# A change to a kernel

A Trainium2 kernel in Tile. Each change is traced through the code before it is run; then its result is given, and at the end why.

## The inputs

From the reference program:

~~~python
kernel_name = 'mk_hybrid_d1_jaxref_r8_71bbf6'
~~~

The reference program's inputs, by name, type and shape:

~~~text
L0_attn_a_in_features: float32 [8, 512, 128]
L0_attn_a_w_q: float32 [1024, 128]
L0_attn_a_w_k: float32 [1024, 128]
L0_attn_a_w_v: float32 [1024, 128]
L0_attn_a_w_o: float32 [128, 1024]
L0_attn_b_Wq: float32 [16, 128, 64]
L0_attn_b_Wk: float32 [16, 128, 64]
L0_attn_b_Wv: float32 [16, 128, 64]
L0_attn_b_Wo: float32 [1024, 128]
L0_attn_b_gamma: float32 [128]
L0_attn_b_beta: float32 [128]
L0_ffn_Win: float32 [128, 64]
L0_ffn_bin_: float32 [64]
L0_ffn_W1: float32 [64, 16]
L0_ffn_b1: float32 [64, 16]
L0_ffn_W2: float32 [64, 16]
L0_ffn_b2: float32 [64]
L0_ffn_Wout: float32 [64, 128]
L0_ffn_bout: float32 [128]
~~~

## The kernel

This version passes the check below.

~~~python
from contextlib import ExitStack
import concourse.bass as bass
import concourse.tile as tile
from concourse import act_sets
from concourse import mybir
from concourse.masks import make_identity
from concourse._compat import with_exitstack
FP = mybir.dt.float32
HP = mybir.dt.float16
BF = mybir.dt.bfloat16
AF = mybir.ActivationFunctionType
ALU = mybir.AluOpType
AX = mybir.AxisListType
PSUM = bass.MemoryType.PSUM
NEG = -1.0e30
BIG = 3.0e38
ACT_SET = [t.name for t in act_sets.SETS].index("natural_log_exp_and_others")
TCOPTS = dict(schedule_with_timeline_sim=True)
WS = 64.0
SIDE_PER = 1
A_WAIT = 8
W_LN = 3
W_Y = 2
W_T = 2
T_POST = 20
T_PREB = 20
T_PREA = 36
T_PREV = 40
W_V = 3
W_P = 4
QKB = 4
G1_HEAD = 6
G1_RATE = 2
T_PREB0 = 34
LEAD = 20
HI = "p"
LAG = 2
MS = 16.0
@with_exitstack
def block_kernel(
    ctx: ExitStack,
    tc: tile.TileContext,
    x: bass.AP,
    a_wq: bass.AP,
    a_wk: bass.AP,
    a_wv: bass.AP,
    a_wo: bass.AP,
    b_wq: bass.AP,
    b_wk: bass.AP,
    b_wv: bass.AP,
    b_wo: bass.AP,
    gamma: bass.AP,
    beta: bass.AP,
    f_win: bass.AP,
    f_bin: bass.AP,
    f_w1: bass.AP,
    f_b1: bass.AP,
    f_w2: bass.AP,
    f_b2: bass.AP,
    f_wout: bass.AP,
    f_bout: bass.AP,
    out: bass.AP,
):
    nc = tc.nc
    B, S, D = x.shape
    H, _, E = b_wq.shape
    NCH = S // 128
    NP = H // 2
    INNER = f_w1.shape[1]
    M = f_win.shape[1]
    HK = INNER // 2
    NB = NCH * (NCH + 1) // 2
    OFF = [128 * (i * (i + 1) // 2) for i in range(NCH)]
    TOT = NB * 128
    const = ctx.enter_context(tc.tile_pool(name="const", bufs=1))
    psS = ctx.enter_context(tc.tile_pool(name="psS", bufs=3, space=PSUM))
    psM = ctx.enter_context(tc.tile_pool(name="psM", bufs=2, space=PSUM))
    psO = ctx.enter_context(tc.tile_pool(name="psO", bufs=1, space=PSUM))
    psF = ctx.enter_context(tc.tile_pool(name="psF", bufs=1, space=PSUM))
    psY = ctx.enter_context(tc.tile_pool(name="psY", bufs=1, space=PSUM))
    xpool = ctx.enter_context(tc.tile_pool(name="x", bufs=1))
    xs = {}
    def load(b):
        xs[b] = xpool.tile([128, NCH, D], FP, name=f"x{b}", tag=f"x_{b % 3}")
        nc.sync.dma_start(out=xs[b], in_=x[b].rearrange("(c p) d -> p c d", p=128))
    load(0)
    nc.scalar.add_instruction(
        mybir.InstLoadActFuncSet(
            name=nc.get_next_instruction_name(), act_func_set_id=ACT_SET, ins=[], outs=[]
        )
    )
    ident = const.tile([128, 128], FP, name="ident")
    make_identity(nc, ident)
    maskf = const.tile([128, 128], FP, name="maskf")
    nc.gpsimd.memset(maskf, 0.0)
    nc.gpsimd.affine_select(
        maskf, maskf, pattern=[[-1, 128]], compare_op=ALU.is_ge, fill=NEG, base=0,
        channel_multiplier=1,
    )
    mask = const.tile([128, S], BF, name="mask")
    nc.vector.memset(mask[:, : S - 128], 0.0)
    nc.vector.tensor_copy(mask[:, S - 128 :], maskf)
    MH = const.tile([128, D], HP, name="MH")
    ML = const.tile([128, D], HP, name="ML")
    GH = const.tile([128, D], HP, name="GH")
    GL = const.tile([128, D], HP, name="GL")
    wq = [const.tile([128, H * E], HP, name=f"wq{i}") for i in range(2)]
    wk = [const.tile([128, H * E], HP, name=f"wk{i}") for i in range(2)]
    wv = [const.tile([128, H * E], HP, name=f"wv{i}") for i in range(2)]
    wo = const.tile([128, NP, D], FP, name="wo")
    win2 = const.tile([128, 2, M], FP, name="win2")
    w1p = const.tile([128, HK], FP, name="w1p")
    b1p = const.tile([128, HK], FP, name="b1p")
    w2p = const.tile([128, HK], FP, name="w2p")
    b2p = const.tile([128, 1], FP, name="b2p")
    binp = const.tile([128, 1], FP, name="binp")
    wout2 = const.tile([128, D], FP, name="wout2")
    bout3 = const.tile([3, NCH, D], HP, name="bout3")
    ones3 = const.tile([3, 128], HP, name="ones3")
    nc.vector.memset(ones3, 1.0)
    gammab = const.tile([128, D], FP, name="gammab")
    betab = const.tile([128, D], FP, name="betab")
    sm = ctx.enter_context(tc.tile_pool(name="sm", bufs=4))
    yp = ctx.enter_context(tc.tile_pool(name="yp", bufs=2))
    ytp = ctx.enter_context(tc.tile_pool(name="ytp", bufs=2))
    qkp = ctx.enter_context(tc.tile_pool(name="qk", bufs=2))
    ppool = ctx.enter_context(tc.tile_pool(name="pp", bufs=3))
    fp_ = ctx.enter_context(tc.tile_pool(name="ffn", bufs=2))
    def flat(t):
        return t.rearrange("p a b -> p (a b)")
    def wait(n):
        for _ in range(n):
            yield
    def ln_stats(src, eps):
        st = sm.tile([128, NCH, 6], FP, name="st")
        mv = sm.tile([128, NCH, 2], FP, name="mv", bufs=6)
        rs = sm.tile([128, NCH], FP, name="rs", bufs=6)
        ve = sm.tile([128, NCH], FP, name="ve")
        nw = sm.tile([128, NCH], FP, name="nw")
        for c in range(NCH):
            nc.vector.bn_stats(st[:, c, :], src[:, c, :])
        for c in range(NCH):
            nc.vector.bn_aggr(mv[:, c, :], st[:, c, :])
        nc.vector.tensor_scalar(ve, mv[:, :, 1], eps, None, ALU.add)
        nc.scalar.activation(rs, ve, AF.Ln)
        nc.scalar.activation(rs, rs, AF.Exp, scale=-0.5)
        yield from wait(W_LN)
        nc.vector.tensor_tensor(nw, rs, rs, ALU.mult)
        nc.vector.tensor_tensor(nw, nw, ve, ALU.mult)
        nc.vector.tensor_scalar(nw, nw, -0.5, 1.5, ALU.mult, ALU.add)
        nc.vector.tensor_tensor(rs, rs, nw, ALU.mult)
        return mv, rs
    def layernorm(src, dst, eps):
        mv, rs = yield from ln_stats(src, eps)
        for c in range(NCH):
            nc.vector.tensor_scalar(
                dst[:, c, :], src[:, c, :], mv[:, c, 0:1], rs[:, c : c + 1], ALU.subtract, ALU.mult
            )
        yield from wait(W_Y)
    def transposed(y):
        p = psM.tile([128, 512], FP, name="yT", tag="psM")
        for c in range(NCH):
            nc.tensor.transpose(p[:, c * 128 : c * 128 + 128], y[:, c, :], ident)
        return p
    def split(dst_hi, dst_lo, p):
        nc.scalar.copy(dst_hi, p)
        nc.vector.tensor_tensor(dst_lo, p, dst_hi, ALU.subtract)
    def softmax(scores, scale, den):
        pt = ppool.tile([128, TOT], FP, name="P")
        nmx = sm.tile([128, NCH], FP, name="nmx")
        for i in reversed(range(NCH)):
            w = 128 * (i + 1)
            ps = psS.tile([128, 512], FP, name="ps", tag="psS")
            scores(ps, i, w)
            seg = pt[:, OFF[i] : OFF[i] + w]
            nc.vector.tensor_tensor_reduce(
                out=seg, in0=ps[:, :w], in1=mask[:, S - w :], scale=-scale, scalar=BIG,
                op0=ALU.add, op1=ALU.min, accum_out=nmx[:, i : i + 1],
            )
            nc.scalar.activation(
                seg, seg, AF.Exp, bias=nmx[:, i : i + 1], scale=-1.0,
                accum_out=None if den is None else den[:, i : i + 1],
            )
            yield
        phl = phlp.tile([128, 2, TOT], HP, name="phl")
        k = cnt[0] % len(HI)
        cnt[0] += 1
        if HI[k] == "a":
            nc.scalar.copy(phl[:, 0, :], pt)
        elif HI[k] == "v":
            nc.vector.tensor_copy(phl[:, 0, :], pt)
        else:
            nc.gpsimd.tensor_scalar(phl[:, 0, :], pt, 1.0, 0.0, ALU.mult, ALU.add)
        nc.gpsimd.tensor_tensor(phl[:, 1, :], pt, phl[:, 0, :], ALU.subtract)
        if den is None:
            pT = ptp.tile([128, 2 * NB, 128], HP, name="pT")
        else:
            pT = ptp.tile([128, 2 * NB, 128], HP, name="pTa", bufs=1)
        nc.sync.dma_start(pT, phl.rearrange("p a b -> p (a b)"), transpose=True)
        return pT
    def ffn(xb, dst):
        y = yp.tile([128, NCH, D], FP, name="yf", tag="y")
        yield from layernorm(xb, y, 1e-5)
        p = transposed(y)
        yT = ytp.tile([128, S], FP, name="yfT", bufs=1)
        nc.scalar.copy(yT, p)
        yield from wait(W_T)
        s = psF.tile([128, 512], FP, name="sf", tag="psF")
        nc.tensor.matmul(s, flat(win2), yT, start=True, stop=True)
        g = fp_.tile([128, S], FP, name="g", bufs=1)
        for k in range(HK):
            r = fp_.tile([128, S], FP, name="r")
            nc.scalar.activation(r, s, AF.Relu, bias=b1p[:, k : k + 1], scale=w1p[:, k : k + 1])
            if k == 0:
                nc.vector.tensor_scalar(g, r, w2p[:, 0:1], b2p[:, 0:1], ALU.mult, ALU.add)
            else:
                nc.vector.scalar_tensor_tensor(g, r, w2p[:, k : k + 1], g, ALU.mult, ALU.add)
            yield
        po = psF.tile([128, 512], FP, name="fo", tag="psF")
        for c in range(NCH):
            nc.tensor.matmul(
                po[:, c * 128 : c * 128 + 128], g[:, c * 128 : c * 128 + 128], wout2,
                start=(c == 0), stop=False, skip_group_check=True,
            )
        nc.tensor.matmul(
            po, ones3, bout3.rearrange("k a b -> k (a b)"), start=False, stop=True, skip_group_check=True
        )
        nc.vector.tensor_tensor(flat(dst), po, flat(xb), ALU.add)
        yield
    state = {}
    cnt = [0]
    x2s = {}
    a_done = set()
    def pre_a(b):
        if b + 1 < B and b > 0:
            load(b + 1)
        y = yp.tile([128, NCH, D], FP, name="ya", tag="y")
        yield from layernorm(xs[b], y, 1e-5)
        p = transposed(y)
        yh = ytp.tile([128, S], HP, name="yaH", tag="yH", bufs=1)
        yl = ytp.tile([128, S], HP, name="yaL", tag="yL", bufs=1)
        split(yh, yl, p)
        yield from wait(W_T)
        pq = psM.tile([128, 512], FP, name="pq", tag="psM")
        for k, (w, m) in enumerate(((MH, yh), (MH, yl), (ML, yh))):
            nc.tensor.matmul(pq, w, m, start=(k == 0), stop=(k == 2))
        qh = qkp.tile([128, S], HP, name="qaH", bufs=1)
        ql = qkp.tile([128, S], HP, name="qaL", bufs=1)
        split(qh, ql, pq)
        yield from wait(W_T)
        pv = psM.tile([128, 512], FP, name="pv", tag="psM")
        for c in range(NCH):
            sl = slice(c * 128, c * 128 + 128)
            for k, (w, m) in enumerate(((yh, GH), (yl, GH), (yh, GL))):
                nc.tensor.matmul(pv[:, sl], w[:, sl], m, start=(k == 0), stop=(k == 2))
        vh = ytp.tile([128, S], HP, name="vaH", bufs=1)
        vl = ytp.tile([128, S], HP, name="vaL", bufs=1)
        split(vh, vl, pv)
        yield from wait(W_T)
        def scores(ps, i, w):
            sl = slice(i * 128, i * 128 + 128)
            for k, (a, m) in enumerate(((qh, yh), (ql, yh), (qh, yl))):
                nc.tensor.matmul(ps[:, :w], a[:, sl], m[:, :w], start=(k == 0), stop=(k == 2))
        den = sm.tile([128, NCH], FP, name="den")
        pT = yield from softmax(scores, 1.0 / (32.0 * MS), den)
        rd = sm.tile([128, NCH], FP, name="rd")
        nc.vector.tensor_scalar(rd, den, WS, None, ALU.mult)
        nc.vector.reciprocal(rd, rd)
        yield from wait(A_WAIT)
        po = psO.tile([128, 512], FP, name="poa", tag="psO")
        for i in range(NCH):
            n = 3 * (i + 1)
            k = 0
            for j in range(i + 1):
                blk = OFF[i] // 128 + j
                for hl, v in ((0, vh), (0, vl), (1, vh)):
                    nc.tensor.matmul(
                        po[:, i * 128 : i * 128 + 128], pT[:, hl * NB + blk, :],
                        v[:, j * 128 : j * 128 + 128], start=(k == 0), stop=(k == n - 1),
                    )
                    k += 1
        x1 = xpool.tile([128, NCH, D], FP, name=f"x1_{b}", tag="x1")
        for i in range(NCH):
            nc.vector.scalar_tensor_tensor(
                x1[:, i, :], po[:, i * 128 : i * 128 + 128], rd[:, i : i + 1], xs[b][:, i, :],
                ALU.mult, ALU.add,
            )
        yield
        x2s[b] = xpool.tile([128, NCH, D], FP, name=f"x2_{b}", tag=f"x2_{b % 3}")
        yield from ffn(x1, x2s[b])
        a_done.add(b)
    def pre_b(b):
        while b not in a_done:
            yield
        x2 = x2s[b]
        yb = yp.tile([128, NCH, D], FP, name="yb", tag="yb", bufs=2)
        yield from layernorm(x2, yb, 1e-5)
        p = transposed(yb)
        yh = ytp.tile([128, S], HP, name="ybH", tag="ybH")
        yl = ytp.tile([128, S], HP, name="ybL", tag="ybL")
        split(yh, yl, p)
        yield from wait(W_T)
        state[b] = [x2, yb, yh, yl]
    def pre_v(b):
        while b not in state:
            yield
        yh, yl = state[b][2:]
        VH = vpool.tile([128, NCH, H, E + 1], HP, name="VH")
        VL = vpool.tile([128, NCH, H, E], HP, name="VL")
        nc.gpsimd.memset(VH[:, :, :, E : E + 1], WS)
        state[b] += [VH, VL]
        for c in range(NCH):
            for g in range(2):
                sl = slice(c * 128, c * 128 + 128)
                gs = slice(g * 512, g * 512 + 512)
                pv = psM.tile([128, 512], FP, name="pvb", tag="psM")
                for k, (a, m) in enumerate(((yh, wv[0]), (yl, wv[0]), (yh, wv[1]))):
                    nc.tensor.matmul(pv, a[:, sl], m[:, gs], start=(k == 0), stop=(k == 2))
                hs = slice(g * 8, g * 8 + 8)
                split(VH[:, c, hs, :E], VL[:, c, hs, :], pv.rearrange("p (h e) -> p h e", e=E))
                yield from wait(W_V)
    def proj(b, p):
        while b not in state:
            yield
        yh, yl = state[b][2:4]
        ws = slice(p * 128, p * 128 + 128)
        hl = {}
        for nm, w in (("q", wq), ("k", wk)):
            hi = qkp.tile([128, S], HP, name=f"{nm}H", bufs=2 if nm == "q" else QKB)
            lo = qkp.tile([128, S], HP, name=f"{nm}L", bufs=2 if nm == "k" else QKB)
            pq = psM.tile([128, 512], FP, name=f"p{nm}", tag="psM")
            for k, (a, m) in enumerate(((w[0], yh), (w[0], yl), (w[1], yh))):
                nc.tensor.matmul(pq, a[:, ws], m, start=(k == 0), stop=(k == 2))
            split(hi, lo, pq)
            hl[nm] = (hi, lo)
            if nm == "q":
                yield from wait(W_P)
        qH, qL = hl["q"]
        kH, kL = hl["k"]
        QA = qkp.tile([128, 2, S], HP, name="QA", bufs=QKB)
        KA = qkp.tile([128, 2, S], HP, name="KA", bufs=QKB)
        for h in range(2):
            r = slice(64 * h, 64 * h + 64)
            nc.sync.dma_start(out=QA[0:64, h], in_=qH[r])
            nc.sync.dma_start(out=QA[64:128, h], in_=qH[r])
            nc.sync.dma_start(out=KA[0:64, h], in_=kH[r])
            nc.sync.dma_start(out=KA[64:128, h], in_=kL[r])
        pend[(b, p)] = (QA, KA, qL, kH)
    def soft(b, p):
        QA, KA, qL, kH = pend.pop((b, p))
        pTs = []
        for h in range(2):
            r = slice(64 * h, 64 * h + 64)
            def scores(ps, i, w):
                sl = slice(i * 128, i * 128 + 128)
                nc.tensor.matmul(ps[:, :w], QA[:, h, sl], KA[:, h, :w], start=True, stop=False)
                nc.tensor.matmul(ps[:, :w], qL[r, sl], kH[r, :w], start=False, stop=True)
            pTs.append((yield from softmax(scores, 1.0 / (8.0 * WS * WS), None)))
        pend2[(b, p)] = pTs
    def apply(b, p):
        if p == 0:
            pys[b] = psY.tile([128, 512], FP, name="py", tag="psY")
        py = pys[b]
        VH, VL = state[b][4:]
        pTs = pend2.pop((b, p))
        on = otp.tile([128, NCH, 2 * E], FP, name="on")
        for h in range(2):
            po = psO.tile([128, NCH, E + 1], FP, name="pob", tag="psO")
            hd = 2 * p + h
            for i in range(NCH):
                for j in range(i + 1):
                    blk = OFF[i] // 128 + j
                    nc.tensor.matmul(
                        po[:, i, :], pTs[h][:, blk, :], VH[:, j, hd, :], start=(j == 0), stop=False
                    )
                    nc.tensor.matmul(
                        po[:, i, :E], pTs[h][:, blk, :], VL[:, j, hd, :], start=False, stop=False
                    )
                    nc.tensor.matmul(
                        po[:, i, :], pTs[h][:, NB + blk, :], VH[:, j, hd, :], start=False, stop=(j == i)
                    )
                yield
            rd = sm.tile([128, NCH], FP, name="rdb")
            nc.vector.reciprocal(rd, po[:, :, E])
            nc.vector.tensor_tensor(
                on[:, :, h * E : h * E + E], po[:, :, :E],
                rd.unsqueeze(2).to_broadcast([128, NCH, E]), ALU.mult,
            )
        pt = transposed(on)
        oT = otp.tile([128, S], FP, name="oT")
        nc.scalar.copy(oT, pt)
        yield
        for c in range(NCH):
            sl = slice(c * 128, c * 128 + 128)
            nc.tensor.matmul(
                py[:, sl], oT[:, sl], wo[:, p, :], start=(p == 0 and c == 0), stop=(p == NP - 1),
                skip_group_check=True,
            )
        if p == NP - 1:
            z = yp.tile([128, NCH, D], FP, name="z", tag="z", bufs=1)
            nc.vector.tensor_tensor(flat(z), py, flat(state[b][1]), ALU.add)
            zs[b] = z
    def post(b):
        x2 = x2s[b]
        z = zs[b]
        nc.gpsimd.tensor_tensor(x2, x2, betab.unsqueeze(1).to_broadcast([128, NCH, D]), ALU.add)
        mv, rs = yield from ln_stats(z, 1e-3)
        x3 = xpool.tile([128, NCH, D], FP, name=f"x3_{b}", tag="x3")
        for c in range(NCH):
            nc.vector.scalar_tensor_tensor(
                z[:, c, :], z[:, c, :], mv[:, c, 0:1], gammab, ALU.subtract, ALU.mult
            )
        for c in range(NCH):
            nc.vector.scalar_tensor_tensor(
                x3[:, c, :], z[:, c, :], rs[:, c : c + 1], x2[:, c, :], ALU.mult, ALU.add
            )
        yield
        yield from ffn(x3, x3)
        nc.sync.dma_start(out=out[b].rearrange("(c p) d -> p c d", p=128), in_=x3)
    def chain(*gs):
        for g in gs:
            yield from g
    pend, pend2, pys, zs = {}, {}, {}, {}
    def drain(*gs):
        for g in gs:
            for _ in g:
                pass
    with tc.tile_pool(name="wld", bufs=1) as wp:
        OC = a_wq.shape[0] // 128
        aq = wp.tile([128, OC, D], FP, name="aq")
        ak = wp.tile([128, OC, D], FP, name="ak")
        av = wp.tile([128, OC, D], FP, name="av")
        ao = wp.tile([128, OC * 128], FP, name="ao")
        nc.sync.dma_start(out=aq, in_=a_wq.rearrange("(c p) d -> p c d", p=128))
        nc.scalar.dma_start(out=ak, in_=a_wk.rearrange("(c p) d -> p c d", p=128))
        nc.sync.dma_start(out=av, in_=a_wv.rearrange("(c p) d -> p c d", p=128))
        nc.scalar.dma_start(out=ao, in_=a_wo)
        load(1)
        wraw = []
        for i, w in enumerate((b_wq, b_wk, b_wv)):
            t = wp.tile([128, H, E], FP, name=f"wraw{i}")
            nc.scalar.dma_start(out=t, in_=w.rearrange("h d e -> d h e"))
            wraw.append(t)
        nc.scalar.dma_start(out=wo, in_=b_wo.rearrange("(c p) d -> p c d", p=128))
        for hh in range(2):
            r = slice(64 * hh, 64 * hh + 64)
            nc.sync.dma_start(out=win2[:, hh, :], in_=f_win)
            nc.sync.dma_start(out=w1p[r, :], in_=f_w1[:, hh * HK : hh * HK + HK])
            nc.sync.dma_start(out=b1p[r, :], in_=f_b1[:, hh * HK : hh * HK + HK])
            nc.sync.dma_start(out=w2p[r, :], in_=f_w2[:, hh * HK : hh * HK + HK])
            nc.sync.dma_start(out=binp[r, :], in_=f_bin.unsqueeze(1))
            nc.sync.dma_start(out=wout2[r, :], in_=f_wout)
        nc.vector.memset(b2p, 0.0)
        nc.sync.dma_start(out=b2p[0:64, :], in_=f_b2.unsqueeze(1))
        bt = wp.tile([1, 3, D], FP, name="bt")
        bh = wp.tile([1, 3, NCH, D], HP, name="bh")
        nc.sync.dma_start(out=bt[:, 0, :], in_=f_bout.unsqueeze(0))
        for k in range(3):
            nc.vector.tensor_copy(bh[:, k], bt[:, k : k + 1, :].to_broadcast([1, NCH, D]))
            if k < 2:
                nc.vector.tensor_tensor(bt[:, k + 1, :], bt[:, k, :], bh[:, k, 0, :], ALU.subtract)
            nc.sync.dma_start(out=bout3[k : k + 1], in_=bh[:, k])
        nc.sync.dma_start(out=gammab, in_=gamma.partition_broadcast(128))
        nc.sync.dma_start(out=betab, in_=beta.partition_broadcast(128))
        g0 = pre_a(0)
        for _ in range(W_LN + W_Y):
            next(g0)
        pm = psM.tile([128, 512], FP, name="pm", tag="psM")
        for c in range(OC):
            nc.tensor.matmul(pm[:, :D], aq[:, c, :], ak[:, c, :], start=(c == 0), stop=(c == OC - 1))
        nc.scalar.activation(MH, pm[:, :D], AF.Copy, scale=MS)
        nc.vector.scalar_tensor_tensor(ML, pm[:, :D], MS, MH, ALU.mult, ALU.subtract)
        aoT = wp.tile([128, OC, 128], FP, name="aoT")
        for g in range(2):
            pt = psM.tile([128, 512], FP, name="pt", tag="psM")
            for k in range(4):
                c = g * 4 + k
                nc.tensor.transpose(pt[:, k * 128 : k * 128 + 128], ao[:, c * 128 : c * 128 + 128], ident)
            nc.vector.tensor_copy(aoT[:, g * 4 : g * 4 + 4, :].rearrange("p a b -> p (a b)"), pt)
        pg = psM.tile([128, 512], FP, name="pg", tag="psM")
        for c in range(OC):
            nc.tensor.matmul(pg[:, :D], av[:, c, :], aoT[:, c, :], start=(c == 0), stop=(c == OC - 1))
        nc.scalar.activation(GH, pg[:, :D], AF.Copy, scale=WS)
        nc.vector.scalar_tensor_tensor(GL, pg[:, :D], WS, GH, ALU.mult, ALU.subtract)
        for _ in range(2 * W_T):
            next(g0)
        nc.vector.scalar_tensor_tensor(b1p, w1p, binp, b1p, ALU.mult, ALU.add)
        for t, w in zip(wraw, (wq, wk, wv)):
            tf = t.rearrange("p h e -> p (h e)")
            nc.scalar.activation(w[0], tf, AF.Copy, scale=WS)
            nc.vector.scalar_tensor_tensor(w[1], tf, WS, w[0], ALU.mult, ALU.subtract)
    vpool = ctx.enter_context(tc.tile_pool(name="vp", bufs=2))
    ptp = ctx.enter_context(tc.tile_pool(name="ptp", bufs=6))
    phlp = ctx.enter_context(tc.tile_pool(name="phl", bufs=3))
    otp = ctx.enter_context(tc.tile_pool(name="otp", bufs=2))
    units = [(b, p) for b in range(B) for p in range(NP)]
    NU = len(units)
    drain(g0, pre_b(0), proj(0, 0))
    g1 = pre_a(1)
    for _ in range(G1_HEAD):
        next(g1)
    start = {}
    def at(t, g):
        start.setdefault(t, []).append(g)
    for u in range(NU):
        b, p = units[u]
        if u >= LAG:
            pass
        at(8 * (u + LAG), apply(b, p))
        at(8 * u, soft(b, p))
        if u > 0:
            at(max(0, 8 * u - LEAD), proj(b, p))
    for b in range(B):
        t0 = 64 * b
        if b > 0:
            at(t0 + T_POST, post(b - 1))
        if b + 1 < B:
            at(t0 + (T_PREB if b else T_PREB0), pre_b(b + 1))
            at(t0 + T_PREV, pre_v(b + 1))
        if b + 2 < B:
            at(t0 + T_PREA, pre_a(b + 2))
    live = [pre_v(0)]
    t = 0
    while live or t <= max(start):
        live = start.get(t, []) + live
        live = [g for g in live if next(g, 0) is None]
        for _ in range(G1_RATE):
            next(g1, None)
        t += 1
    drain(post(B - 1))
_INS = [
    'L0_attn_a_in_features', 'L0_attn_a_w_q', 'L0_attn_a_w_k', 'L0_attn_a_w_v', 'L0_attn_a_w_o',
    'L0_attn_b_Wq', 'L0_attn_b_Wk', 'L0_attn_b_Wv', 'L0_attn_b_Wo', 'L0_attn_b_gamma', 'L0_attn_b_beta',
    'L0_ffn_Win', 'L0_ffn_bin_', 'L0_ffn_W1', 'L0_ffn_b1', 'L0_ffn_W2', 'L0_ffn_b2', 'L0_ffn_Wout', 'L0_ffn_bout',
]
_OUTS = [((8, 512, 128), 'float32')]
def kernel(**inputs):
    import numpy as _np
    import concourse.bacc as _bacc
    import concourse.tile as _tile
    from concourse import mybir as _mybir
    from concourse.bass_utils import run_bass_kernel_spmd as _run
    nc = _bacc.Bacc("TRN2", target_bir_lowering=False, num_devices=1)
    arrays, args = {}, []
    for name in _INS:
        a = _np.ascontiguousarray(inputs[name])
        arrays[f"in_{name}_dram"] = a
        args.append(nc.dram_tensor(f"in_{name}_dram", a.shape, _mybir.dt.from_np(a.dtype), kind="ExternalInput").ap())
    for i, (shape, dtype) in enumerate(_OUTS):
        dt = _mybir.dt.from_np(_np.dtype(dtype))
        args.append(nc.dram_tensor(f"out_{i}_dram", shape, dt, kind="ExternalOutput").ap())
    with _tile.TileContext(nc, **TCOPTS) as tc:
        block_kernel(tc, *args)
    r = _run(nc, [arrays], core_ids=[0])
    got = tuple(r.results[0][f"out_{i}_dram"] for i in range(len(_OUTS)))
    return got[0]
~~~

## The check

Each version is built for the chip and then run in the instruction-level simulator with its race detector on. The run must end, and the outputs must be finite and agree with the reference within bounds. A version can fail by a data race, a semaphore race, a deadlock, NaN or inf, wrong values, a read of memory that it has not written, or a refusal by the build. The simulator fills memory that was never written with NaN and refuses most reads of bytes that still belong to an earlier tile. Tile gives a tile its slot at its first write; tiles of one tag take their slots in the order in which the code first writes them, while other ready work may be reordered; a deadlock over slots is found when the kernel is built.

## Change 1, to the kernel above

~~~diff
--- before.py
+++ after.py
@@ -22,20 +22,28 @@
 W_LN = 3
 W_Y = 2
 W_T = 2
+W_D = 5
 T_POST = 20
 T_PREB = 20
 T_PREA = 36
 T_PREV = 40
 W_V = 3
 W_P = 4
-QKB = 4
+QKB = 3
+YENG = "a"
+YHI = "a"
+PPB = 3
+PHB = 3
+PTB = 6
 G1_HEAD = 6
 G1_RATE = 2
 T_PREB0 = 34
 LEAD = 20
 HI = "p"
 LAG = 2
+PR = dict(proj=0, soft=0, apply=0, side=0)
 MS = 16.0
+MB = 16.0
 @with_exitstack
 def block_kernel(
     ctx: ExitStack,
@@ -104,11 +112,11 @@
     ML = const.tile([128, D], HP, name="ML")
     GH = const.tile([128, D], HP, name="GH")
     GL = const.tile([128, D], HP, name="GL")
-    wq = [const.tile([128, H * E], HP, name=f"wq{i}") for i in range(2)]
-    wk = [const.tile([128, H * E], HP, name=f"wk{i}") for i in range(2)]
+    wm = [const.tile([128, H, D], HP, name=f"wm{i}") for i in range(2)]
     wv = [const.tile([128, H * E], HP, name=f"wv{i}") for i in range(2)]
     wo = const.tile([128, NP, D], FP, name="wo")
-    win2 = const.tile([128, 2, M], FP, name="win2")
+    winH = const.tile([128, 2, M], HP, name="winH")
+    winL = const.tile([128, 2, M], HP, name="winL")
     w1p = const.tile([128, HK], FP, name="w1p")
     b1p = const.tile([128, HK], FP, name="b1p")
     w2p = const.tile([128, HK], FP, name="w2p")
@@ -124,7 +132,7 @@
     yp = ctx.enter_context(tc.tile_pool(name="yp", bufs=2))
     ytp = ctx.enter_context(tc.tile_pool(name="ytp", bufs=2))
     qkp = ctx.enter_context(tc.tile_pool(name="qk", bufs=2))
-    ppool = ctx.enter_context(tc.tile_pool(name="pp", bufs=3))
+    ppool = ctx.enter_context(tc.tile_pool(name="pp", bufs=PPB))
     fp_ = ctx.enter_context(tc.tile_pool(name="ffn", bufs=2))
     def flat(t):
         return t.rearrange("p a b -> p (a b)")
@@ -152,11 +160,28 @@
         return mv, rs
     def layernorm(src, dst, eps):
         mv, rs = yield from ln_stats(src, eps)
-        for c in range(NCH):
-            nc.vector.tensor_scalar(
-                dst[:, c, :], src[:, c, :], mv[:, c, 0:1], rs[:, c : c + 1], ALU.subtract, ALU.mult
-            )
+        nb = sm.tile([128, NCH], FP, name="nb")
+        nc.vector.scalar_tensor_tensor(nb, mv[:, :, 0], -1.0, rs, ALU.mult, ALU.mult)
+        for c in range(NCH):
+            if YENG == "a":
+                nc.scalar.activation(
+                    dst[:, c, :], src[:, c, :], AF.Identity, bias=nb[:, c : c + 1], scale=rs[:, c : c + 1]
+                )
+            else:
+                nc.vector.tensor_scalar(
+                    dst[:, c, :], src[:, c, :], rs[:, c : c + 1], nb[:, c : c + 1], ALU.mult, ALU.add
+                )
         yield from wait(W_Y)
+    def turned(y, **kw):
+        yhl = yp.tile([128, 2, S], HP, name="yhl")
+        if YHI == "a":
+            nc.scalar.copy(yhl[:, 0, :], flat(y))
+        else:
+            nc.gpsimd.tensor_scalar(yhl[:, 0, :], flat(y), 1.0, 0.0, ALU.mult, ALU.add)
+        nc.gpsimd.tensor_tensor(yhl[:, 1, :], flat(y), yhl[:, 0, :], ALU.subtract)
+        yT = ytp.tile([128, 2 * NCH, 128], HP, **kw)
+        nc.sync.dma_start(yT, flat(yhl), transpose=True)
+        return flat(yT[:, :NCH, :]), flat(yT[:, NCH:, :])
     def transposed(y):
         p = psM.tile([128, 512], FP, name="yT", tag="psM")
         for c in range(NCH):
@@ -201,12 +226,11 @@
     def ffn(xb, dst):
         y = yp.tile([128, NCH, D], FP, name="yf", tag="y")
         yield from layernorm(xb, y, 1e-5)
-        p = transposed(y)
-        yT = ytp.tile([128, S], FP, name="yfT", bufs=1)
-        nc.scalar.copy(yT, p)
-        yield from wait(W_T)
+        fh, fl = turned(y, name="yfT", bufs=1)
+        yield from wait(W_D)
         s = psF.tile([128, 512], FP, name="sf", tag="psF")
-        nc.tensor.matmul(s, flat(win2), yT, start=True, stop=True)
+        for k, (w, m) in enumerate(((winH, fh), (winL, fh), (winH, fl))):
+            nc.tensor.matmul(s, flat(w), m, start=(k == 0), stop=(k == 2))
         g = fp_.tile([128, S], FP, name="g", bufs=1)
         for k in range(HK):
             r = fp_.tile([128, S], FP, name="r")
@@ -236,11 +260,8 @@
             load(b + 1)
         y = yp.tile([128, NCH, D], FP, name="ya", tag="y")
         yield from layernorm(xs[b], y, 1e-5)
-        p = transposed(y)
-        yh = ytp.tile([128, S], HP, name="yaH", tag="yH", bufs=1)
-        yl = ytp.tile([128, S], HP, name="yaL", tag="yL", bufs=1)
-        split(yh, yl, p)
-        yield from wait(W_T)
+        yh, yl = turned(y, name="yaT", bufs=1)
+        yield from wait(W_D)
         pq = psM.tile([128, 512], FP, name="pq", tag="psM")
         for k, (w, m) in enumerate(((MH, yh), (MH, yl), (ML, yh))):
             nc.tensor.matmul(pq, w, m, start=(k == 0), stop=(k == 2))
@@ -295,11 +316,8 @@
         x2 = x2s[b]
         yb = yp.tile([128, NCH, D], FP, name="yb", tag="yb", bufs=2)
         yield from layernorm(x2, yb, 1e-5)
-        p = transposed(yb)
-        yh = ytp.tile([128, S], HP, name="ybH", tag="ybH")
-        yl = ytp.tile([128, S], HP, name="ybL", tag="ybL")
-        split(yh, yl, p)
-        yield from wait(W_T)
+        yh, yl = turned(yb, name="ybT")
+        yield from wait(W_D)
         state[b] = [x2, yb, yh, yl]
     def pre_v(b):
         while b not in state:
@@ -323,39 +341,26 @@
         while b not in state:
             yield
         yh, yl = state[b][2:4]
-        ws = slice(p * 128, p * 128 + 128)
-        hl = {}
-        for nm, w in (("q", wq), ("k", wk)):
-            hi = qkp.tile([128, S], HP, name=f"{nm}H", bufs=2 if nm == "q" else QKB)
-            lo = qkp.tile([128, S], HP, name=f"{nm}L", bufs=2 if nm == "k" else QKB)
-            pq = psM.tile([128, 512], FP, name=f"p{nm}", tag="psM")
-            for k, (a, m) in enumerate(((w[0], yh), (w[0], yl), (w[1], yh))):
-                nc.tensor.matmul(pq, a[:, ws], m, start=(k == 0), stop=(k == 2))
-            split(hi, lo, pq)
-            hl[nm] = (hi, lo)
-            if nm == "q":
+        qh = qkp.tile([128, 2, S], HP, name="qH", bufs=QKB)
+        ql = qkp.tile([128, 2, S], HP, name="qL", bufs=QKB)
+        for h in range(2):
+            pq = psM.tile([128, 512], FP, name="pq", tag="psM")
+            for k, (w, m) in enumerate(((wm[0], yh), (wm[0], yl), (wm[1], yh))):
+                nc.tensor.matmul(pq, w[:, 2 * p + h, :], m, start=(k == 0), stop=(k == 2))
+            split(qh[:, h, :], ql[:, h, :], pq)
+            if h == 0:
                 yield from wait(W_P)
-        qH, qL = hl["q"]
-        kH, kL = hl["k"]
-        QA = qkp.tile([128, 2, S], HP, name="QA", bufs=QKB)
-        KA = qkp.tile([128, 2, S], HP, name="KA", bufs=QKB)
-        for h in range(2):
-            r = slice(64 * h, 64 * h + 64)
-            nc.sync.dma_start(out=QA[0:64, h], in_=qH[r])
-            nc.sync.dma_start(out=QA[64:128, h], in_=qH[r])
-            nc.sync.dma_start(out=KA[0:64, h], in_=kH[r])
-            nc.sync.dma_start(out=KA[64:128, h], in_=kL[r])
-        pend[(b, p)] = (QA, KA, qL, kH)
+        pend[(b, p)] = (qh, ql)
     def soft(b, p):
-        QA, KA, qL, kH = pend.pop((b, p))
+        qh, ql = pend.pop((b, p))
+        yh, yl = state[b][2:4]
         pTs = []
         for h in range(2):
-            r = slice(64 * h, 64 * h + 64)
             def scores(ps, i, w):
                 sl = slice(i * 128, i * 128 + 128)
-                nc.tensor.matmul(ps[:, :w], QA[:, h, sl], KA[:, h, :w], start=True, stop=False)
-                nc.tensor.matmul(ps[:, :w], qL[r, sl], kH[r, :w], start=False, stop=True)
-            pTs.append((yield from softmax(scores, 1.0 / (8.0 * WS * WS), None)))
+                for k, (a, m) in enumerate(((qh, yh), (ql, yh), (qh, yl))):
+                    nc.tensor.matmul(ps[:, :w], a[:, h, sl], m[:, :w], start=(k == 0), stop=(k == 2))
+            pTs.append((yield from softmax(scores, 1.0 / (8.0 * MB), None)))
         pend2[(b, p)] = pTs
     def apply(b, p):
         if p == 0:
@@ -442,9 +447,10 @@
             nc.scalar.dma_start(out=t, in_=w.rearrange("h d e -> d h e"))
             wraw.append(t)
         nc.scalar.dma_start(out=wo, in_=b_wo.rearrange("(c p) d -> p c d", p=128))
+        winr = wp.tile([128, 2, M], FP, name="winr")
         for hh in range(2):
             r = slice(64 * hh, 64 * hh + 64)
-            nc.sync.dma_start(out=win2[:, hh, :], in_=f_win)
+            nc.sync.dma_start(out=winr[:, hh, :], in_=f_win)
             nc.sync.dma_start(out=w1p[r, :], in_=f_w1[:, hh * HK : hh * HK + HK])
             nc.sync.dma_start(out=b1p[r, :], in_=f_b1[:, hh * HK : hh * HK + HK])
             nc.sync.dma_start(out=w2p[r, :], in_=f_w2[:, hh * HK : hh * HK + HK])
@@ -485,13 +491,40 @@
         for _ in range(2 * W_T):
             next(g0)
         nc.vector.scalar_tensor_tensor(b1p, w1p, binp, b1p, ALU.mult, ALU.add)
-        for t, w in zip(wraw, (wq, wk, wv)):
-            tf = t.rearrange("p h e -> p (h e)")
-            nc.scalar.activation(w[0], tf, AF.Copy, scale=WS)
-            nc.vector.scalar_tensor_tensor(w[1], tf, WS, w[0], ALU.mult, ALU.subtract)
+        nc.vector.tensor_scalar(w1p, w1p, 1.0 / WS, None, ALU.mult)
+        nc.scalar.activation(flat(winH), flat(winr), AF.Copy, scale=WS)
+        nc.vector.scalar_tensor_tensor(flat(winL), flat(winr), WS, flat(winH), ALU.mult, ALU.subtract)
+        tf = flat(wraw[2])
+        nc.scalar.activation(wv[0], tf, AF.Copy, scale=WS)
+        nc.vector.scalar_tensor_tensor(wv[1], tf, WS, wv[0], ALU.mult, ALU.subtract)
+        wT = []
+        for i in range(2):
+            t = wp.tile([128, NP, D], FP, name=f"wT{i}")
+            tf = flat(wraw[i])
+            for g in range(NP // 4):
+                pt = psM.tile([128, 512], FP, name="ptw", tag="psM")
+                for k in range(4):
+                    c = g * 4 + k
+                    nc.tensor.transpose(pt[:, k * 128 : k * 128 + 128], tf[:, c * 128 : c * 128 + 128], ident)
+                (nc.scalar.copy if i else nc.vector.tensor_copy)(flat(t[:, g * 4 : g * 4 + 4, :]), pt)
+            wT.append(t)
+        for g in range(H // 4):
+            pt = psM.tile([128, 512], FP, name="pmb", tag="psM")
+            for k in range(4):
+                hd = g * 4 + k
+                r = slice(64 * (hd % 2), 64 * (hd % 2) + 64)
+                nc.tensor.matmul(
+                    pt[:, k * 128 : k * 128 + 128], wT[0][r, hd // 2, :], wT[1][r, hd // 2, :],
+                    start=True, stop=True,
+                )
+            hs = slice(g * 4, g * 4 + 4)
+            nc.scalar.activation(flat(wm[0][:, hs, :]), pt, AF.Copy, scale=MB)
+            nc.vector.scalar_tensor_tensor(
+                flat(wm[1][:, hs, :]), pt, MB, flat(wm[0][:, hs, :]), ALU.mult, ALU.subtract
+            )
     vpool = ctx.enter_context(tc.tile_pool(name="vp", bufs=2))
-    ptp = ctx.enter_context(tc.tile_pool(name="ptp", bufs=6))
-    phlp = ctx.enter_context(tc.tile_pool(name="phl", bufs=3))
+    ptp = ctx.enter_context(tc.tile_pool(name="ptp", bufs=PTB))
+    phlp = ctx.enter_context(tc.tile_pool(name="phl", bufs=PHB))
     otp = ctx.enter_context(tc.tile_pool(name="otp", bufs=2))
     units = [(b, p) for b in range(B) for p in range(NP)]
     NU = len(units)
@@ -500,16 +533,14 @@
     for _ in range(G1_HEAD):
         next(g1)
     start = {}
-    def at(t, g):
-        start.setdefault(t, []).append(g)
+    def at(t, g, k="side"):
+        start.setdefault(t, []).append((g, PR[k]))
     for u in range(NU):
         b, p = units[u]
-        if u >= LAG:
-            pass
-        at(8 * (u + LAG), apply(b, p))
-        at(8 * u, soft(b, p))
+        at(8 * (u + LAG), apply(b, p), "apply")
+        at(8 * u, soft(b, p), "soft")
         if u > 0:
-            at(max(0, 8 * u - LEAD), proj(b, p))
+            at(max(0, 8 * u - LEAD), proj(b, p), "proj")
     for b in range(B):
         t0 = 64 * b
         if b > 0:
@@ -519,11 +550,16 @@
             at(t0 + T_PREV, pre_v(b + 1))
         if b + 2 < B:
             at(t0 + T_PREA, pre_a(b + 2))
-    live = [pre_v(0)]
+    live = [(pre_v(0), 0)]
     t = 0
+    def step(g, pr):
+        if pr:
+            with tc.high_priority(offset=pr):
+                return next(g, 0) is None
+        return next(g, 0) is None
     while live or t <= max(start):
         live = start.get(t, []) + live
-        live = [g for g in live if next(g, 0) is None]
+        live = [g for g in live if step(*g)]
         for _ in range(G1_RATE):
             next(g1, None)
         t += 1
~~~

### Trace

1. Hunks in order.
- Constants: `W_D=5`, `QKB=3`, `MB=16`; `PR` is all zero.
- `wq`/`wk` become `wm[0..1]` [128,16,128] fp16; `win2` becomes `winH`/`winL` fp16.
- `layernorm` moves to ScalarE Identity with `nb`, `rs`.
- New `turned`: tile `yhl` [128,2,512] fp16, and a DMA transpose on `nc.sync` into `yT` [128,8,128].
- `ffn`, `pre_a`, `pre_b` call `turned` in place of the PE transpose; `ffn` uses three matmuls into `sf`.
- `proj` uses `wm`, tags `qH`/`qL` with 3 slots; the `QA`/`KA` DMAs go. `soft` reads `yh`, `yl` from `state[b]`.
- Setup: `winr`, scaling of `w1p`, `wT`, and the `pmb` matmuls in tag `psM`.
- Scheduler: tuples and `step`.

2. Shapes. S=512, D=128, NCH=4. `gs` spans 2×512 and E=64 (slices of 64 rows per head), so H=16, NP=8. `win2` [128,2,M] gives 128 output partitions, so M=64.

3. `layernorm`. `nb = (mv0 * -1) * rs`, and the activation gives `rs*x + nb = (x - mean)*rs`. Both pointer operands are fp32 [128,1] slices in SBUF. Identity is a cheap function; the Trainium skill, "ScalarE: Activation LUTs", says identity is in every table set, so the loaded set serves it. `nb` is written in full before its slices are read.

4. `turned`. `flat(yhl)` is [128,1024], column `hl*512 + c*128 + d`. The destination block k receives columns k*128..k*128+127 turned, the same form as `pT`. Blocks 0-3 give hi as [d, c*128+token], blocks 4-7 give lo. Both slices are contiguous, so `flat` yields [128,512]. Dtype is 2 bytes, the destination is SBUF, the queue is sync, the same stream as the `pT` transposes, so no second transposing stream appears. GpSimd's subtract reads SBUF only; its read of `yhl[:,0]` follows `nc.scalar.copy` by a tracked dependency.

5. `ffn` scale. `winH + winL = 64*Win`, so `s` is 64 times the old value. `b1p = w1p*binp + b1p` is written before `w1p` is scaled by 1/64, on the same engine and in that order. Then `w1p/64 * 64*s + b1p` equals the old argument. Is `ffn` of batch 0 traced before these writes? The setup advances `g0` by 5 and then by 4 steps. The first five end on the last yield of `wait(W_Y)`. Step 6 runs `turned` and yields; steps 7-9 stay inside `wait(W_D)`, which has 5 yields. `MH` is written between steps 5 and 6, and `pq` is traced only in `drain`. All weight writes precede their readers.

6. Score algebra. `wT[i][:, c, :]` is the transpose of columns c*128..c*128+127 of `flat(wraw[i])`: partitions 0-63 hold head 2c, 64-127 head 2c+1. For `hd`, `wT[0][r].T @ wT[1][r]` is Wq·Wkᵀ [d,d']. `proj` computes `wm.T @ yT`, which is (y·M)ᵀ; `scores` gives y_q·M·y_kᵀ times MB, and the scale is `1/(8*MB)`. The index `2*p+h` runs 0..15 and matches `hd = 2*p+h` in `apply`. The algebra agrees with the old code.

7. Slots of `ybT`, two in `ytp`. Batch b now needs it until `soft(b,7)`, which starts at t=64b+56 and ends about 8 ticks later. `pre_b(b+1)` writes the other slot at about 64b+25. `pre_b(b+2)` takes the first slot at about 64b+89, after the last read. For `qH` with 3 slots: `proj(u)` starts at 8u-20 and writes at once; the slot's previous user `soft(u-3)` runs from 8u-24 to 8u-16, so some of its score matmuls are traced after this write. The waiting ScalarE copy holds a `psM` bank. `soft(u-3)` needs `psS`, `P`, `phl`, `pT`. `pT` slots free through `apply(u-6)`, started at 8u-32, whose `transposed(on)` at about 8u-24 is traced before `proj(u)`. At start, proj 0, 1, 2 fill three slots and proj 3 at t=4 waits for `soft(0)`, which needs no `psM`. No cycle is found; the margin is one slot.

8. Space in `wld`. Additions are `wT` 2×4096 bytes and `winr` 512 bytes per partition. `wm` is 8192 bytes against 8192×... the count: `wq`+`wk` were 4×2048 = 8192 bytes, `wm` is 2×4096 = 8192. The qk pool loses `QA`, `KA` (16 KiB) and the four hi/lo tags (12 KiB), and gains 12 KiB. `yhl` adds 4 KiB. The total shrinks.

9. The `pmb` loop, g=0. One tile `pt` [128,512] fp32, which is one 2 KiB bank.
- k=0: hd=0, `r`=0:64, output columns 0:128, all 128 partitions.
- k=1: hd=1, `r`=64:128, columns 128:256.
- k=2: hd=2, `r`=0:64, columns 256:384.
- k=3: hd=3, `r`=64:128, columns 384:512.
The last group, g=3, heads 12-15, alternates the same way. The operands have K=64 and start at partition 0 or 64, so consecutive matmuls sit in different row tiles of the array.

10. Is anything ordering these four writes? Each has `start=True, stop=True` and its own columns, so none depends on another by data; clearing the bits is harmless because nothing accumulates. Both `wT` tiles are complete before the loop, so no wait falls between k=0 and k=1. The four are neighbours on TensorE with queue order only. The Trainium skill, "PSUM — Partial Sum Buffer", states that different row tiles may not access the same bank at the same time, that software must synchronise them, and that such writes into one bank and quadrant raise the collision error. The Trainium skill, "TensorE: Matmul & The Clock Gate", says matmuls in distinct row groups run concurrently, starting about 4 ns apart; in-order start and end do not prevent the overlap. Tile serialises same-bank pairs of two engines, but leaves two TensorE writes to queue order. All four write every quadrant of the same bank.

11. Does the old `soft` disprove this? It wrote `ps` with a full K=128 matmul and then one with `qL[r]`, K=64. The first occupied all rows, so the two shared rows, and each `ps` saw only one `r`. The `pmb` pair uses disjoint rows 0:64 and 64:128 into one bank. The cases differ, and the conflict of step 10 stands.

12. Remaining places. The `ptw` transposes use all 128 partitions into one bank, a single row tile, followed by one reader per tile. `wm[0]` by ScalarE and `wm[1]` by VectorE both read `pt`; the second also reads `wm[0]`, which orders them. `step` never enters `high_priority` since every `pr` is 0.

13. Weighing. Values, shapes, space and first writes close in steps 3-8. A slot cycle on `qH` is possible but was not found. The `pmb` matmuls write one PSUM bank from two row tiles with nothing but queue order between them, on every schedule, during setup and before the main loop. The forecast is a PSUM bank conflict reported as a data race at the k=0, k=1 pair.

Verdict before the run: it fails with a data race (chance of passing: 22 in 100).

### Result

The version failed with a data race.

~~~text
PsumBankConflict: PSUM bank conflict (core 0): PE WRITE(pmb_279) and the earlier PE WRITE(pmb_279) both use PSUM bank 3, partitions 0-31, and nothing orders them: the earlier instruction is PE instruction #41 and engine PE is only synchronized with PE instructions through #36. PSUM collision: two Tensor Engine matmuls from different row tiles (stationary operands at SBUF partitions 0 and 64, tiling mode 64x128) write the same PSUM bank quadrant (partitions 0-127 and 0-127) without ordering. The PE array runs different row tiles of one tiling mode concurrently; on trn2 this is NRT error 1004 (PSUM_COLLISION) at 4 or more fp32 columns per matmul and silently wrong sums at 1-2 columns.
Prior Instruction I-280 :  PE Matmult wait:S[Activation_49]>=10 out=[dt.float32@pmb_279_set:[[512, 128], [1, 128]]] in=[dt.float32@wT1_266_set:[[1024, 64], [1, 128]], dt.float32@wT0_253_set:[[1024, 64], [1, 128]]] start_tensor_calc=True stop_tensor_calc=True tile_size=(64, 128) tile_position=(0, 0) 
Current Instruction I-281 :  PE Matmult out=[dt.float32@pmb_279_set+128:[[512, 128], [1, 128]]] in=[dt.float32@wT1_266_set+65536:[[1024, 64], [1, 128]], dt.float32@wT0_253_set+65536:[[1024, 64], [1, 128]]] start_tensor_calc=True stop_tensor_calc=True tile_size=(64, 128) tile_position=(64, 0) 
~~~

## Trying a fix

Step 10 found it: I-280 and I-281 are k=0 and k=1, rows 0 and 64, both writing `pmb_279`, bank 3, with PE synchronised only through #36, before #41. Each `pt` needs one row tile: even heads fill `wm` slots 0-7, odd heads 8-15, and `proj` indexes accordingly.

~~~diff
--- before.py
+++ after.py
@@ -347,5 +347,5 @@
             pq = psM.tile([128, 512], FP, name="pq", tag="psM")
             for k, (w, m) in enumerate(((wm[0], yh), (wm[0], yl), (wm[1], yh))):
-                nc.tensor.matmul(pq, w[:, 2 * p + h, :], m, start=(k == 0), stop=(k == 2))
+                nc.tensor.matmul(pq, w[:, h * NP + p, :], m, start=(k == 0), stop=(k == 2))
             split(qh[:, h, :], ql[:, h, :], pq)
             if h == 0:
@@ -513,7 +513,7 @@
             for k in range(4):
                 hd = g * 4 + k
-                r = slice(64 * (hd % 2), 64 * (hd % 2) + 64)
+                r = slice(64 * (hd // NP), 64 * (hd // NP) + 64)
                 nc.tensor.matmul(
-                    pt[:, k * 128 : k * 128 + 128], wT[0][r, hd // 2, :], wT[1][r, hd // 2, :],
+                    pt[:, k * 128 : k * 128 + 128], wT[0][r, hd % NP, :], wT[1][r, hd % NP, :],
                     start=True, stop=True,
                 )
~~~

Tiles g=0,1 use rows 0:64 and g=2,3 rows 64:128, so no bank holds writes from both without an evacuation between them. Slot `h*NP+p` holds head 2p+h, matching `VH` in `apply`. No tile, byte or instruction is added. What remains is a fault hidden behind setup. Tracing their order shows no cycle, so passing is likely. Chance of passing: 84 in 100.

The patched version passed the check.

The run confirms the patch in the simulator; the patched version was not run on a chip. It cures the fault: each `pt` now holds matmuls of one row tile, and no wait is added. All of the change stays; only the head order inside `wm` differs, by halves instead of interleaved. The three edits belong together and were tested as one. The printed code shows no other place to mend.

## Why change 1 failed

The rule that decides is the one that step 10 takes from the PSUM page: two row tiles may not write one bank quadrant at the same time, and software has to order them. Before the change the only K=64 matmuls were those with `qL[r]` in `soft`, and each `ps` saw only one `r`. By that page a chip would be harmed: at 128 columns per matmul, status 1004 (not run on a chip).

The trace in hindsight. Steps 9 and 10 decided it.

Step 7 is off in one count: "`pre_b(b+1)` writes the other slot at about 64b+25" fails for b=0, where `T_PREB0 = 34` puts the write at t=39 at the earliest; the conclusion is unchanged.

The patched version keeps `QKB = 3`, which settles step 7's slot-cycle doubt. Step 4's block order of the DMA transpose rested on analogy with `pT`; the pass supports it in the simulator only.

To carry over. When matmuls with K below 128 take operands from different start partitions, list the PSUM tile each one writes: matmuls from different row tiles of one tiling mode that write one 32-partition quadrant of one bank need a wait or an explicit drain between them, or else separate banks or quadrants; disjoint output columns are not enough.
